# A change to a kernel

A Trainium2 kernel in raw Bass. Each change is traced through the code before it is run; then its result is given, and at the end why.

## The inputs

The reference program's inputs, by name, type and shape:

~~~text
L0_attn_x: float32 [8, 512, 128]
L0_attn_ln_w: float32 [128]
L0_attn_ln_b: float32 [128]
L0_attn_in_proj_w: float32 [128, 512]
L0_attn_conv_w: float32 [256, 4]
L0_attn_conv_b: float32 [256]
L0_attn_x_proj_w: float32 [256, 40]
L0_attn_dt_proj_w: float32 [8, 256]
L0_attn_dt_proj_b: float32 [256]
L0_attn_A_log: float32 [256, 16]
L0_attn_D_param: float32 [256]
L0_attn_out_proj_w: float32 [256, 128]
L0_attn_res_scale: float32 [1]
L0_ffn_router_w: float32 [128, 14]
L0_ffn_rms_w: float32 [14, 128]
L0_ffn_w1: float32 [14, 128, 256]
L0_ffn_w2: float32 [14, 256, 128]
L0_ffn_rms_w_s: float32 [2, 128]
L0_ffn_w1_s: float32 [2, 128, 256]
L0_ffn_w2_s: float32 [2, 256, 128]
L1_attn_w_q: float32 [128, 64]
L1_attn_w_k: float32 [128, 64]
L1_attn_w_v1: float32 [128, 64]
L1_attn_w_v2: float32 [64, 128]
L1_ffn_ln_scale: float32 [128]
L1_ffn_ln_bias: float32 [128]
L1_ffn_gate_w: float32 [8, 128]
L1_ffn_Wg: float32 [8, 128, 256]
L1_ffn_Wu: float32 [8, 128, 256]
L1_ffn_Wd: float32 [8, 256, 128]
L1_ffn_sWg: float32 [128, 256]
L1_ffn_sWu: float32 [128, 256]
L1_ffn_sWd: float32 [256, 128]
~~~

## The kernel

This version passes the check below. Parts that the changes do not touch are left out, as marked.

~~~python
import concourse.bass as bass
from concourse import mybir
from contextlib import ExitStack
def mamba_moe_attention_moe_kernel(nc: bass.Bass, A: dict, out: bass.AP):
    f32 = mybir.dt.float32
    bf16 = mybir.dt.bfloat16
    f32r = mybir.dt.float32r
    i32 = mybir.dt.int32
    ALU = mybir.AluOpType
    ACT = mybir.ActivationFunctionType
    AX = mybir.AxisListType
    P = 128
    NB, L, D = A["L0_attn_x"].shape
    TPB = L // P
    NT = NB * TPB
    NTOK = NB * L
    DI = A["L0_attn_D_param"].shape[0]
    NG = DI // P
    TAPS = A["L0_attn_conv_w"].shape[1]
    PAD = TAPS - 1
    NS = A["L0_attn_A_log"].shape[1]
# ... lines 22 to 26 left out
    HID = A["L0_ffn_w1"].shape[2]
# ... lines 28 to 33 left out
    TOPK1_EPS = 1e-5
    NEG = -1e30
    R = 512
    CAP = NTOK
    EXPERTS = (E0, E1)
# ... lines 39 to 45 stand in the diff
            return ctx.enter_context(nc.sbuf_tensor(name, shape, dt))
        def sem(name):
            return ctx.enter_context(nc.semaphore(name))
        x = sb("x", [P, NT, D])
        xT = sb("xT", [P, NB, PAD + L])
        with ExitStack() as during_blocks:
            wb_hi = during_blocks.enter_context(nc.sbuf_tensor("wb_hi", [P, 4, 3 * HID], f32r))
            wb_lo = during_blocks.enter_context(nc.sbuf_tensor("wb_lo", [P, 4, 3 * HID], f32r))
        big3 = sb("big3", [P, NG, NTOK])
        xm = big3
        ident = sb("ident", [P, P])
        cmask = sb("cmask", [P, P], bf16)
# ... lines 58 to 70 stand in the diff
        sm = sb("sm", [P, 20, NT])
# ... lines 72 to 75 left out
        cum = sb("cum", [P, E0], bf16)
# ... lines 77 to 82 stand in the diff
        wr = sb("wr", [P, E0])
# ... lines 84 to 91 left out
        with ExitStack() as early:
            dt = early.enter_context(nc.sbuf_tensor("softplus_dt", [P, NG, NTOK], f32))
            arena = early.enter_context(nc.sbuf_tensor("arena", [P, 40, L], f32))
            sel = early.enter_context(nc.sbuf_tensor("sel", [NS, NS, P], f32))
# ... lines 96 to 103 stand in the diff
        w_raw = sb("w_raw", [P, 4, 3 * HID])
        ws_raw = sb("ws_raw", [P, 4 * HID])
        ws_hi = sb("ws_hi", [P, 4 * HID], f32r)
# ... lines 107 to 113 stand in the diff
        x_hi = sb("x_hi", [P, 2, L], f32r)
        x_lo = sb("x_lo", [P, 2, L], f32r)
# ... lines 116 to 118 left out
        hv = sb("hv", [P, 2, L])
# ... lines 120 to 126 stand in the diff
        SPAN = (2, 1)
        GTS = [n * TPB for n in SPAN]
        NGRS = [NB // n for n in SPAN]
        SCRATCH, FIELD2, FIELD3, MASKS, BELOW = slice(0, 2), 2, 3, slice(4, 6), 6
        ps = [ctx.enter_context(nc.psum_tensor(f"ps{i}", [P, 2, L], f32)) for i in range(4)]
        lnw, lnb = cols[:, 0:1], cols[:, 1:2]
        convb = cols[:, 2:2 + NG]
        dtb = cols[:, 4:4 + NG]
        Dp = cols[:, 6:6 + NG]
# ... lines 136 to 142 stand in the diff
        dbxT = [arena[:, 4 + 2 * i:6 + 2 * i, :].rearrange("p h (q c) -> p (h q) c", c=DI) for i in range(3)]
# ... lines 144 to 149 left out
        TRB = [ps[0][:, j, :] for j in range(2)]
# ... lines 151 to 157 left out
        top1, top2, best2 = (sm[:, k, :] for k in (16, 17, 19))
        best1 = row_best
# ... lines 160 to 166 stand in the diff
        taps_in = sem("taps_in")
        shared_in = sem("shared_in")
        shared_split = sem("shared_split")
        rms_ready = sem("rms_ready")
        zeroed = sem("zeroed")
        stored = sem("stored")
        step = sem("step")
        step_act = sem("step_act")
        step_pool = sem("step_pool")
        phase_done = sem("phase_done")
# ... lines 177 to 201 stand in the diff
        W_BLK = (2 * HID, 3 * HID)
        def by_halves(t):
            return t.rearrange("p (b d) -> p b d", d=D)
        bc_d = nc.dram_tensor("bc_rows", (BC, NTOK), f32).ap()
# ... lines 206 to 218 left out
        smalls += [(vrows[0:1, :], vec("L0_attn_ln_w")), (vrows[1:2, :], vec("L0_attn_ln_b")),
# ... lines 220 to 222 left out
                   (rs, A["L0_attn_res_scale"].rearrange("(a o) -> a o", a=1).to_broadcast([P, 1])),
# ... lines 224 to 229 stand in the diff
                   (wqk[:, 0, :], A["L1_attn_w_q"]), (wqk[:, 1, :], A["L1_attn_w_k"]),
# ... lines 231 to 259 stand in the diff
                    first(b, b % 2)
                if 1 <= b <= NB:
                    second(b - 1, (b - 1) % 2)
                if b >= 2:
                    third(b - 2, b % 2)
# ... lines 265 to 275 stand in the diff
        def batch_at(k, j):
            return j if j < SHARED_FIRST[k] else j - NBLK[k]
        def job_of(k, i):
            return SHARED_FIRST[k] + i
        def start_of(k, j):
            blocks = min(max(j - SHARED_FIRST[k], 0), NBLK[k])
            return (j - blocks) * UNITS[k] + blocks * NH
# ... lines 283 to 285 left out
        def units(k):
            return start_of(k, jobs(k))
        def job_from(k, U):
            if not 0 <= U < units(k):
                return None
            j, q = unit(k, U)
            return None if q else j
        def job_until(k, U):
            if not 0 <= U < units(k):
                return None
            j = unit(k, U)[0]
            return j if start_of(k, j + 1) == U + 1 else None
        def at_least(eng, s, n):
            if n > 0:
                eng.wait_ge(s, n)
# ... lines 301 to 308 stand in the diff
        vs = [ring[:, 2 + j, :] for j in range(2)]
        pr = [ring[:, 4 + 4 * j:8 + 4 * j, :] for j in range(2)]
# ... lines 311 to 316 stand in the diff
            return 0 <= b < NB
# ... lines 318 to 321 left out
        @block.sync
# ... lines 323 to 329 stand in the diff
                sp.dma_start(x[:, w, :], x_d[:, w, :]).then_inc(x_in[h_], 16)
            for dst, src in smalls[1::2]:
                sp.dma_start(dst, src).then_inc(loaded, 16)
# ... lines 333 to 362 left out
            def experts(k):
# ... lines 364 to 366 left out
                def load_weights(i):
                    at_least(sp, s["w"], i - 3)
                    if k == 0:
                        at_least(sp, s["xl"], job_of(k, i - 4) + 1 if i >= 4 else 0)
                    e = sp.value_load(table[0:1, 0, i:i + 1], min_val=0, max_val=EXPERTS[k] - 1)
                    for c, name in enumerate(names):
                        dst = w_raw[:, i % 4, c * HID:(c + 1) * HID]
                        src = A[name][bass.ds(e, 1)]
                        if c < down:
                            sp.dma_start(dst, src.rearrange("o d h -> d (o h)")).then_inc(wt_in[i % 4], 16)
                        else:
                            sp.dma_start(by_halves(dst), src.rearrange("o (b p) d -> p (o b) d", p=P))\
                                .then_inc(wt_in[i % 4], 16)
                    if k == 0:
                        sp.dma_start(rw[:, i % 4:i % 4 + 1], A["L0_ffn_rms_w"][bass.ds(e, 1)].rearrange("o d -> d o"))\
                            .then_inc(wt_in[i % 4], 16)
                def by_tile(rows):
# ... lines 384 to 410 stand in the diff
                sp.dma_start(ws_raw[:, c * HID:(c + 1) * HID], A[name]).then_inc(shared_in, 16)
# ... lines 412 to 421 stand in the diff
        N_SMALL = 16 * len(smalls)
        @block.gpsimd
        def _(pool):
            n = [0]
            def link(ins):
                n[0] += 1
                ins.then_inc(step_pool, 1)
                pool.wait_ge(step_pool, n[0])
# ... lines 430 to 492 left out
            def split_weights(src, hi, lo, done):
                link(nc.gpsimd.tensor_copy(hi, src))
                nc.gpsimd.tensor_tensor(lo, src, hi, ALU.subtract).then_inc(done, 1)
            def send(k):
                GT = GTS[k]
                for G in range(NGRS[k]):
                    pool.wait_ge(ln[1 + 2 * k]["norm"], SPAN[k] * (G + 1))
                    pool.wait_ge(gt[k]["slot"], G + 1)
                    for t in range(G * GT, (G + 1) * GT):
                        for q in range(2):
                            pool.indirect_dma_start(
                                out=xs, out_offset=bass.IndirectOffsetOnAxis(ap=slot[:, q, t:t + 1], axis=0),
# ... lines 505 to 531 stand in the diff
            link(nc.gpsimd.iota(order[:, :], pattern=[[1, 32]], base=0, channel_multiplier=0,
                                allow_small_or_imprecise_dtypes=True))
            link(nc.gpsimd.tensor_scalar(region[:, :], order[:, 0:E0], float(CAP // P), None, ALU.mult))
            pool.sem_inc(consts, 1)
# ... lines 536 to 541 left out
            number_rows(0)
# ... lines 543 to 548 stand in the diff
            number_rows(1)
# ... lines 550 to 552 left out
        def _(act):
            n = [0]
            def link(ins):
                n[0] += 1
                ins.then_inc(step_act, 1)
                act.wait_ge(step_act, n[0])
            def evacuate(k, banks, scale=None, bias=None):
                s = ln[k]
# ... lines 561 to 567 stand in the diff
                    else:
                        high = xT_hi[:, bass.ds(b, 1), PAD:].rearrange("p o t -> p (o t)")
                        nc.scalar.activation(dst, banks[j], ACT.Identity, scale=scale, bias=bias)
                        nc.scalar.activation(high, banks[j], ACT.Identity, scale=scale,
                                             bias=bias).then_inc(s["xT"], 1)
                return one
# ... lines 574 to 587 left out
            barrier(act, 1)
# ... lines 589 to 606 stand in the diff
            link(nc.scalar.mul(Aneg[:, :, :], Aneg[:, :, :], -1.0))
            def softplus(b, j):
                act.wait_ge(pre["dtp"], b + 1)
                act.wait_ge(pre["dt"], b + 1 + 2)
# ... lines 611 to 623 stand in the diff
                nc.scalar.activation(bT[:, b % 2, :, :].rearrange("p q n -> p (q n)"), ps[3][:, 1, 0:TPB * NS], ACT.Copy)\
# ... lines 625 to 686 left out
            def moe(k):
# ... lines 688 to 722 left out
                def high_h(U):
                    act.wait_ge(s["um"], U + 1)
                    at_least(act, s["mm2"], U - 3)
                    nc.scalar.activation(h_hi[:, U % 4, :], hv[:, U % 2, :], ACT.Copy).then_inc(s["hi"], 1)
                def copy_y(j):
# ... lines 728 to 733 stand in the diff
# ... lines 734 to 736 left out
# ... lines 737 to 756 stand in the diff
# ... lines 757 to 804 left out
            for t in steps_of_attention():
# ... lines 806 to 826 left out
                if valid(t - 1):
# ... lines 828 to 838 stand in the diff
            def link(ins):
                n[0] += 1
                ins.then_inc(step, 1)
                dve.wait_ge(step, n[0])
# ... lines 843 to 922 left out
            def normalise(scale, b, j):
                s = ln[0]
                dve.wait_ge(s["tr"], b + 1)
                for q in range(TPB):
                    t = b * TPB + q
                    last = nc.vector.tensor_scalar(
                        rows0[:, j, q, :], x[:, bass.ds(t, 1), :].rearrange("p o d -> p (o d)"),
# ... lines 930 to 937 stand in the diff
                    dve.wait_ge(x_in[t // (NT // 2)], 16)
# ... lines 939 to 941 left out
            nc.vector.tensor_tensor(Wk_lo, Wk[:, :, :], Wk_hi, ALU.subtract).then_inc(pre["wk_lo"], 1)
# ... lines 943 to 946 left out
            def norm_and_residual(b, j):
                normalise(r2, b, j)
                for q in range(TPB):
                    t = b * TPB + q
                    xt = x[:, bass.ds(t, 1), :].rearrange("p o d -> p (o d)")
                    nc.vector.tensor_scalar(xt, xt, gain[:, bass.ds(t, 1)], shift[:, bass.ds(t, 1)],
                                            ALU.mult, ALU.add)
            def split(b, j):
# ... lines 955 to 963 stand in the diff
            def soft_dt(b, j):
                w = bass.ds(b * L, L)
                dve.wait_ge(pre["soft"], b + 1)
                own = lt[:, 2 * (j % 2):2 * (j % 2) + 2, :]
                for g in range(NG):
# ... lines 969 to 979 stand in the diff
# ... lines 980 to 1009 left out
                nc.vector.tensor_tensor(yT[b], yT[b], sz[b % 2], ALU.mult).then_inc(po["gated"], 1)
# ... lines 1011 to 1092 left out
            def take_counts(k):
                E = EXPERTS[k]
# ... lines 1095 to 1097 left out
            def lay_out(k):
# ... lines 1099 to 1117 left out
                nc.vector.scalar_tensor_tensor(out=table[:, 1, :], in0=own, scalar=float(CAP), in1=row,
# ... lines 1119 to 1139 stand in the diff
                    dve.wait_ge(blk_in[i % 3], 16 * (turn(k, 3, i) + 1))
# ... lines 1141 to 1143 left out
                def low_weights(i):
                    dve.wait_ge(s["wh"], i + 1)
                    nc.vector.tensor_tensor(wb_lo[:, i % 4, 0:W_BLK[k]], w_raw[:, i % 4, 0:W_BLK[k]],
# ... lines 1147 to 1153 stand in the diff
                    if i is None:
# ... lines 1155 to 1173 left out
                def token_rows(j):
                    dve.wait_ge(s["tr"], j + 1)
                    i = block_of(k, j)
                    if i is None:
                        b = batch_at(k, j)
# ... lines 1179 to 1189 stand in the diff
                            gate_h(U)
                        else:
                            low_h(U)
# ... lines 1193 to 1215 stand in the diff
                        last.then_inc(combined, 1)
            barrier(dve, 7)
# ... lines 1218 to 1249 left out
            for t in steps_of_attention():
                G = ranked(t)
# ... lines 1252 to 1273 left out
                    shifts(2, t + 3)
# ... lines 1275 to 1287 stand in the diff
                s = ln[0]
                pe.sem_inc(s["tr"], 2)
                def one(b, j):
                    pe.wait_ge(s["norm"], b + 1)
                    pe.wait_ge(s["xT"], b + 1)
                    for q in range(TPB):
                        last = nc.tensor.transpose(TRB[j][:, q * P:(q + 1) * P], rows0[:, j, q, :], ident[:, :])
                    last.then_inc(s["tr"], 1)
                return one
            def three(out_, w, hi, lo, start=True, stop=True):
                nc.tensor.matmul(out_, w[0], hi, start=start, stop=False)
                nc.tensor.matmul(out_, w[0], lo, start=False, stop=False)
                return nc.tensor.matmul(out_, w[1], hi, start=False, stop=stop)
# ... lines 1301 to 1307 left out
            barrier(pe, 1)
            pe.wait_ge(pre["wk_lo"], 1)
            def conv(b, j):
# ... lines 1311 to 1320 stand in the diff
                at_least(pe, pre["split"], b - 1)
                pe.wait_ge(pre["dtr"], b + 1)
# ... lines 1323 to 1328 left out
            pe.wait_ge(pre["xm"], NB + 2)
            pe.wait_ge(pre["dtr"], NB + 2)
            def project_dt(b, j):
# ... lines 1332 to 1344 stand in the diff
# ... lines 1345 to 1447 left out
            def count_group(k, G):
                E, GT = EXPERTS[k], GTS[k]
# ... lines 1450 to 1462 left out
            def count_all(k):
                E = EXPERTS[k]
# ... lines 1465 to 1611 left out
            for t in steps_of_attention():
                G = ranked(t)
# ... lines 1614 to 1639 left out
# ... lines 1640 to 1646 stand in the diff
# ... lines 1647 to 1664 left out
~~~

## The check

Each version is built for the chip and then run in the instruction-level simulator with its race detector on. The run must end, and the outputs must be finite and agree with the reference within bounds. A version can fail by a data race, a semaphore race, a deadlock, NaN or inf, wrong values, a read of memory that it has not written, or a refusal by the build. The simulator fills memory that was never written with NaN and refuses most reads of bytes that still belong to an earlier tile.

## Change 1, to the kernel above

~~~diff
--- before.py
+++ after.py
@@ -39,7 +39,8 @@
     NBLK = [(2 * NTOK + e * (R - 1)) // R for e in EXPERTS]
     ROWS = P * 576
     XR = D + 2
-    YROWS = 2 * 2 * NTOK
+    YSLOTS = 4
+    YROWS = 2 * NTOK
     ctx = ExitStack()
     with ctx:
         def sb(name, shape, dt=f32):
@@ -58,13 +59,14 @@
         identb = sb("identb", [P, P], bf16)
         eps = sb("eps", [P, 1])
         bT = sb("bT", [P, 2, TPB, NS])
-        Wk = sb("Wk", [P, TAPS, DI])
+        Wk = sb("Wk", [P, TAPS + 1, P])
         inw = sb("inw", [P, 2 * DI])
         xpw = sb("xpw", [P, NG, BC + RANK])
         dtw = sb("dtw", [RANK, DI])
         opw = sb("opw", [P, NG, D])
         cols = sb("cols", [P, 16])
         Aneg = sb("Aneg", [P, NG, NS])
+        tap_w = sb("tap_w", [P, TAPS])
         wqk = sb("wqk", [P, 3, KD])
         wv2 = sb("wv2", [KD, D])
         stats = sb("stats", [P, NT, 6])
@@ -77,6 +79,8 @@
         region = sb("region", [P, E0], bf16)
         gate = sb("gate", [P, 2, NT])
         slot = sb("slot", [P, 2, NT], i32)
+        PLACES = 2
+        back = sb("back", [P, 2, NT], i32)
         table = sb("table", [P, 2, 32], i32)
         rw = sb("rw", [P, 4])
         zero = sb("zero", [P, 4 * XR])
@@ -96,8 +100,8 @@
         ring = arena[:, 16:36, :]
         XW = NB * (PAD + L)
         with ExitStack() as before_dt:
-            c_hi = before_dt.enter_context(nc.sbuf_tensor("conv_hi", [P, XW + TAPS * DI], f32r))
-            c_lo = before_dt.enter_context(nc.sbuf_tensor("conv_lo", [P, XW + TAPS * DI], f32r))
+            c_hi = before_dt.enter_context(nc.sbuf_tensor("conv_hi", [P, XW + (TAPS + 1) * P], f32r))
+            c_lo = before_dt.enter_context(nc.sbuf_tensor("conv_lo", [P, XW + (TAPS + 1) * P], f32r))
         hx = sb("hx", [P, NT, XR])
         hrow, row_id, row_best = hx[:, :, 0:D], hx[:, :, D], hx[:, :, D + 1]
         late = sb("late", [P, 768])
@@ -107,7 +111,7 @@
         ws_lo = sb("ws_lo", [P, 4 * HID], f32r)
         x_blk = sb("x_blk", [P, 3, R // P, XR])
         dest = sb("dest", [P, 32, R // P], i32)
-        yb = sb("yb", [P, 4, R // P, D])
+        yb = sb("yb", [P, YSLOTS, R // P, D])
         order = late[:, E0 * NT:E0 * NT + 32]
         steps = late[:, E0 * NT + 32:E0 * NT + 32 + NB]
         cnt = late[:, 512:768].rearrange("p (r i) -> p r i", i=32)
@@ -120,7 +124,7 @@
         ya = sb("ya", [P, 2, L])
         tail = sb("tail", [P, 8 * NT * GW])
         yg = big3[:, :, :].rearrange("p g t -> p (g t)").rearrange("p (b t q d) -> p b t q d", t=TPB, q=2, d=D)
-        cwb = ring[:, 0:DI * TAPS // L, :].rearrange("p r t -> p (r t)").rearrange("p (c k) -> p c k", k=TAPS)
+        cwb = ring[:, 0:P * TAPS // L, :].rearrange("p r t -> p (r t)").rearrange("p (c k) -> p c k", k=TAPS)
         rows0 = ring[:, 18:20, :].rearrange("p j (q d) -> p j q d", d=D)
         xnt = ring[:, 14:16, :].rearrange("p j (q d) -> p j q d", d=D)
         gl0 = tail[:, :].rearrange("p (q t e) -> p q t e", t=NT, e=GW)
@@ -136,7 +140,7 @@
         lnsb = cols[:, 8:10]
         rs = rs_sb[:, :]
         xT_hi, xT_lo = (t[:, 0:XW].rearrange("p (b t) -> p b t", t=PAD + L) for t in (c_hi, c_lo))
-        Wk_hi, Wk_lo = (t[:, XW:XW + TAPS * DI].rearrange("p (k c) -> p k c", c=DI) for t in (c_hi, c_lo))
+        Wk_hi, Wk_lo = (t[:, XW:XW + (TAPS + 1) * P].rearrange("p (k c) -> p k c", c=P) for t in (c_hi, c_lo))
         R0, R1 = BC, BC + RANK
         av, lt, dtr, bc_out = ring[:, 0:4, :], ring[:, 4:8, :], ring[:, 8:8 + NB, :], ring[:, 16:18, :]
         dA = [arena[:, 2 * i:2 * i + 2, :] for i in range(2)]
@@ -160,7 +164,6 @@
         loaded = sem("loaded")
         consts = sem("consts")
         ZERO, IDENT, MASKED, TABLES = range(1, 5)
-        carried = sem("carried")
         made_pe, made_act = sem("made_pe"), sem("made_act")
         VECS, GATES, CONST, SCALES, SIDES, PRODUCTS = range(1, 7)
         x_in = [sem(f"x_in{k}") for k in range(2)]
@@ -177,25 +180,29 @@
         def sems(prefix, names):
             return {n: sem(f"{prefix}_{n}") for n in names.split()}
         ln = [sems(f"ln{k}", "mom root " * (k > 1) + "num " * (k > 0) + "norm tr xT") for k in range(4)]
-        pre = sems("pre", "wk wk_hi wk_lo x_lo conv xm xp dtr split dtp absd soft dsum dt")
+        pre = sems("pre", "wk wk_hi wk_lo x_lo conv xm xp dtr split dtp soft dt tap taps")
         bc_sent = [sem(f"bc_sent{k}") for k in range(2)]
         bc_got = [sem(f"bc_got{k}") for k in range(2)]
         cs_in = [sem(f"cs_in{k}") for k in range(4)]
         sc = sems("sc", "u bt btc ut utc da dbt dbx bb own scan hc ns y")
         po = sems("po", "z sz gated tr gc o add")
         gt = [sems(f"gt{k}", "lt hot prefix slot cum table" + " tk rz root" * k) for k in range(2)]
-        mo = [sems(f"mo{k}", "sent xt xh xl id wh w h hi lo mm2 ye tr te " + " g sil um" * k) for k in range(2)]
+        mo = [sems(f"mo{k}", "sent xt xh xl w h hi lo mm2 ye tr te " + " g sil um id wh" * k) for k in range(2)]
         combined = sem("combined")
-        gate_in, gate_exp = sem("gate_in"), sem("gate_exp")
+        gated, weighed = sem("gated"), sem("weighed")
+        FIRST_LOGITS, SECOND_LOGITS, SECOND_GATES = range(1, 4)
         blk_in = [sem(f"blk_in{i}") for i in range(3)]
         wt_in = [sem(f"wt_in{i}") for i in range(4)]
-        y_out = [sem(f"y_out{i}") for i in range(4)]
-        got = [sem(f"got{b}") for b in range(4)]
+        y_out = [sem(f"y_out{i}") for i in range(3)]
+        y_sent = [sem(f"y_sent{i}") for i in range(YSLOTS)]
+        y_in = [sem(f"y_in{i}") for i in range(3)]
+        got = [sem(f"got{b}") for b in range(3)]
         at = sems("at", "q qe v ve s mx p pt pts o add")
         block = ctx.enter_context(nc.Block())
         x_d = A["L0_attn_x"].rearrange("b (k p) d -> p (b k) d", p=P)
         out_d = out.rearrange("b (k p) d -> p (b k) d", p=P)
         xs = nc.dram_tensor("xs", (ROWS, XR), f32).ap()
+        ys = nc.dram_tensor("ys", (NBLK[0] * R, D), f32).ap()
         yd = nc.dram_tensor("yd", (YROWS, D), f32).ap()
         W1, W2 = slice(0, HID), slice(HID, 2 * HID)
         UP, DOWN = slice(HID, 2 * HID), slice(2 * HID, 3 * HID)
@@ -224,6 +231,7 @@
                    (Aneg[:, :, :], A["L0_attn_A_log"].rearrange("(g p) n -> p g n", p=P)),
                    (opw[:, :, :], A["L0_attn_out_proj_w"].rearrange("(g p) n -> p g n", p=P)),
                    (dtw[:, :], A["L0_attn_dt_proj_w"]),
+                   (tap_w[:, :], A["L0_attn_conv_w"][P:2 * P, :]),
                    (wr[:, :], A["L0_ffn_router_w"]),
                    (gwr[:, :], A["L1_ffn_gate_w"]),
                    (rmsr[0:E0, :], A["L0_ffn_rms_w"]), (rmsr[E0:E0 + E0S, :], A["L0_ffn_rms_w_s"]),
@@ -231,29 +239,15 @@
                    (wqk[:, 2, :], A["L1_attn_w_v1"]), (wv2[:, :], A["L1_attn_w_v2"])]
         xpw_d = A["L0_attn_x_proj_w"].rearrange("(g p) n -> p g n", p=P)
         smalls += [(xpw[:, :, 0:BC], xpw_d[:, :, RANK:RANK + BC]), (xpw[:, :, BC:], xpw_d[:, :, 0:RANK])]
-        BARRIERS = (1, 3, 4, 7, 8, 11, 12)
+        BARRIERS = (1, 3, 4, 7, 8, 11)
         def ended(n):
             return 3 * (1 + BARRIERS.index(n))
         def barrier(eng, n):
             eng.drain().then_inc(phase_done, 1)
             eng.wait_ge(phase_done, ended(n))
-        def fours(eng, one):
-            with eng.Fori(0, NB // 4) as i:
-                for j in range(4):
-                    one(i * 4 + j, j)
-        def thrice_skewed(eng, first, second, third):
-            first(0, 0)
-            first(1, 1)
-            second(0, 0)
-            with eng.Fori(0, NB // 2 - 1) as i:
-                for j in range(2):
-                    b = i * 2 + j
-                    first(b + 2, j)
-                    second(b + 1, 1 - j)
-                    third(b, j)
-            second(NB - 1, 1)
-            third(NB - 2, 0)
-            third(NB - 1, 1)
+        def fours(one):
+            for b in range(NB):
+                one(b, b % 4)
         def thrice_unrolled(first, second, third):
             for b in range(NB + 2):
                 if b < NB:
@@ -265,11 +259,13 @@
         UNITS = (4, 2)
         AHEAD = (3, 2)
         LOOK = (2, 1)
-        SEND_LAG = 4
-        Y_OUT = 16 * (R // P)
+        STORE_LAG = 6
+        Y_SENT = 16 * (R // P)
+        LOADS_AHEAD = 3
         def jobs(k):
             return NB + NBLK[k]
         SHARED_FIRST = (4, 4)
+        SUMMED_WITHIN = 4
         def block_of(k, j):
             i = j - SHARED_FIRST[k]
             return i if 0 <= i < NBLK[k] else None
@@ -301,8 +297,6 @@
         def turn(k, slots, i):
             before = 0 if k == 0 else (NBLK[0] + slots - 1 - i % slots) // slots
             return before + i // slots
-        def carry(eng):
-            eng.sem_inc(carried, 1)
         sz, gy = [[ring[:, r + 2 * j:r + 2 * j + 2, :] for j in range(2)] for r in (0, 4)]
         yT = [big3[:, :, b * L:(b + 1) * L] for b in range(NB)]
         qT = [ring[:, j, :] for j in range(2)]
@@ -311,6 +305,8 @@
         pt = ring[:, 12:14, :]
         w_qk, w_v = (ring[:, 16, r * P:(r + 1) * P] for r in range(2))
         wT = [ring[0:KD, 17, r * P:(r + 1) * P] for r in range(3)]
+        def by_scalar(b):
+            return range(2) if b % 2 else range(1, 2)
         def steps_of_attention():
             return range(-3, NB + 2)
         def valid(b):
@@ -323,7 +319,7 @@
         def _(sp):
             sp.dma_start(inw[:, :], A["L0_attn_in_proj_w"]).then_inc(taps_in, 16)
             sp.dma_start(cwb[:, :, :].rearrange("p c k -> p (c k)"),
-                         A["L0_attn_conv_w"].rearrange("(a c) k -> a (c k)", a=1).to_broadcast([P, DI * TAPS]))\
+                         A["L0_attn_conv_w"][0:P, :].rearrange("(a c) k -> a (c k)", a=1).to_broadcast([P, P * TAPS]))\
                 .then_inc(taps_in, 16)
             for h_ in range(2):
                 w = slice(h_ * NT // 2, (h_ + 1) * NT // 2)
@@ -384,27 +380,49 @@
                     return rows.rearrange("(q p) d -> p q d", p=P)
                 def load_rows(i):
                     at_least(sp, s["xt"], i - 2)
-                    at_least(sp, s["id"], i - 2)
+                    if k:
+                        at_least(sp, s["id"], i - 2)
                     r = sp.value_load(table[0:1, 1, i:i + 1], min_val=0, max_val=ROWS - R)
                     sp.dma_start(x_blk[:, i % 3, :, :], by_tile(xs[bass.ds(r, R), :])).then_inc(blk_in[i % 3], 16)
+                def store_rows(i):
+                    sp.wait_ge(s["te"], job_of(k, i) + 1)
+                    sp.dma_start(by_tile(ys[i * R:(i + 1) * R, :]), yb[:, i % 3, :, :])\
+                        .then_inc(y_out[i % 3], 16)
                 def load_outputs(b):
-                    if b >= 4:
-                        sp.wait_ge(combined, k * NB + b - 3)
-                    first = (k * NB + b) * 2 * L
+                    if b >= 3:
+                        sp.wait_ge(combined, NB + b - 2)
+                    first = b * 2 * L
                     src = yd[first:first + 2 * L, :].rearrange("(p j) d -> p (j d)", p=P)
-                    sp.dma_start(yg[:, b, :, :, :].rearrange("p t q d -> p (t q d)"), src).then_inc(got[b % 4], 16)
+                    sp.dma_start(yg[:, b, :, :, :].rearrange("p t q d -> p (t q d)"), src).then_inc(y_in[b % 3], 16)
                 sp.wait_ge(gt[k]["table"], 1)
                 for i in range(4):
                     load_weights(i)
                 sp.wait_ge(s["sent"], 16 * 2 * NT)
+                if k == 0:
+                    for i in range(NBLK[0] + STORE_LAG):
+                        if i < NBLK[0]:
+                            load_rows(i)
+                            if i >= 4:
+                                load_weights(i)
+                        if i >= STORE_LAG:
+                            store_rows(i - STORE_LAG)
+                    return
                 for i in range(NBLK[k]):
                     load_rows(i)
                     if i >= 4:
                         load_weights(i)
-                for i in range(NBLK[k], NBLK[k] + 4):
-                    sp.wait_ge(y_out[i % 4], Y_OUT * turn(k, 4, i))
+                for i in range(NBLK[k], NBLK[k] + YSLOTS):
+                    sp.wait_ge(y_sent[i % YSLOTS], Y_SENT * (i // YSLOTS))
                 for b in range(NB):
                     load_outputs(b)
+                    if b >= LOADS_AHEAD:
+                        store_result(b - LOADS_AHEAD)
+                for b in range(NB - LOADS_AHEAD, NB):
+                    store_result(b)
+            def store_result(c):
+                sp.wait_ge(combined, NB + c + 1)
+                w = slice(c * TPB, (c + 1) * TPB)
+                sp.dma_start(out_d[:, w, :], x[:, w, :]).then_inc(stored, 16)
             experts(0)
             sp.wait_ge(phase_done, ended(8))
             for c, name in enumerate(("L1_ffn_sWg", "L1_ffn_sWu")):
@@ -412,10 +430,6 @@
             sp.dma_start(by_halves(ws_raw[:, DOWN]), A["L1_ffn_sWd"].rearrange("(b p) d -> p b d", p=P))\
                 .then_inc(shared_in, 16)
             experts(1)
-            for c in range(NB):
-                sp.wait_ge(combined, NB + c + 1)
-                w = slice(c * TPB, (c + 1) * TPB)
-                sp.dma_start(out_d[:, w, :], x[:, w, :]).then_inc(stored, 16)
             sp.wait_ge(stored, 16 * NB)
         SHARED_IN = (16 * 2 * E0S, 16 * 2 * E0S + 16 * 3)
         W_IN = (16 * 3, 16 * 3)
@@ -505,27 +519,40 @@
                                 in_=hx[:, t, :], in_offset=None).then_inc(mo[k]["sent"], 16)
             def number_rows(k):
                 link(nc.gpsimd.iota(row_id.rearrange("p (b t) -> p b t", t=TPB), pattern=[[2 * L, NB], [2, TPB]],
-                                    base=k * 2 * NTOK, channel_multiplier=2 * TPB,
+                                    base=0 if k else 1 << 20, channel_multiplier=2 * TPB,
                                     allow_small_or_imprecise_dtypes=True))
             def experts(k):
                 s = mo[k]
                 n_ = W_BLK[k]
-                def low_weights(i):
-                    pool.wait_ge(s["wh"], i + 1)
-                    nc.gpsimd.tensor_tensor(wb_lo[:, i % 4, 0:n_], w_raw[:, i % 4, 0:n_], wb_hi[:, i % 4, 0:n_],
-                                            ALU.subtract).then_inc(s["w"], 1)
+                if k == 0:
+                    for i in range(NBLK[0]):
+                        pool.wait_ge(wt_in[i % 4], W_IN[0] * (turn(0, 4, i) + 1))
+                        if i >= 4:
+                            pool.wait_ge(s["mm2"], start_of(0, job_of(0, i - 4) + 1))
+                        split_weights(w_raw[:, i % 4, 0:n_], wb_hi[:, i % 4, 0:n_], wb_lo[:, i % 4, 0:n_], s["w"])
+                    return
                 def send_outputs(i):
                     pool.wait_ge(s["te"], job_of(k, i) + 1)
                     for q in range(R // P):
                         pool.indirect_dma_start(
                             out=yd, out_offset=bass.IndirectOffsetOnAxis(ap=dest[:, i, q:q + 1], axis=0),
-                            in_=yb[:, i % 4, q, :], in_offset=None, bounds_check=YROWS - 1,
-                            oob_is_err=False).then_inc(y_out[i % 4], 16)
-                for i in range(NBLK[k] + SEND_LAG):
-                    if k and i < NBLK[k]:
-                        low_weights(i)
-                    if i >= SEND_LAG:
-                        send_outputs(i - SEND_LAG)
+                            in_=yb[:, i % YSLOTS, q, :], in_offset=None, bounds_check=YROWS - 1,
+                            oob_is_err=False).then_inc(y_sent[i % YSLOTS], 16)
+                for i in range(NBLK[k]):
+                    send_outputs(i)
+            def fetch():
+                pool.wait_ge(gt[0]["table"], PLACES)
+                for i in range(NBLK[0], NBLK[0] + 3):
+                    pool.wait_ge(y_out[i % 3], 16 * (i // 3))
+                for b in range(NB):
+                    if b >= 3:
+                        pool.wait_ge(combined, b - 2)
+                    for q in range(2):
+                        for t in range(TPB):
+                            pool.indirect_dma_start(
+                                out=yg[:, b, t, q, :], out_offset=None, in_=ys[0:NBLK[0] * R, :],
+                                in_offset=bass.IndirectOffsetOnAxis(ap=back[:, q, b * TPB + t:b * TPB + t + 1], axis=0))\
+                                .then_inc(got[b % 3], 16)
             pool.wait_ge(phase_done, ended(4))
             link(nc.gpsimd.iota(steps[:, :], pattern=[[R, NB]], base=0, channel_multiplier=0,
                                 allow_small_or_imprecise_dtypes=True))
@@ -543,6 +570,7 @@
             pool.wait_ge(zeroed, 16 * 2 * NB)
             send(0)
             experts(0)
+            fetch()
             pool.wait_ge(shared_in, SHARED_IN[1])
             split_weights(ws_raw[:, 0:3 * HID], ws_hi[:, 0:3 * HID], ws_lo[:, 0:3 * HID], shared_split)
             pool.wait_ge(mo[0]["sent"], 16 * 2 * NT)
@@ -561,7 +589,6 @@
                 act.sem_inc(s["xT"], 2)
                 def one(b, j):
                     act.wait_ge(s["tr"], b + 1 + 2)
-                    carry(act)
                     dst = xT[:, bass.ds(b, 1), PAD:].rearrange("p o t -> p (o t)")
                     if scale is None:
                         nc.scalar.activation(dst, banks[j], ACT.Copy).then_inc(s["xT"], 1)
@@ -589,18 +616,28 @@
             act.sem_inc(pre["xm"], 2)
             def silu_conv(b, j):
                 act.wait_ge(pre["conv"], b + 1)
-                carry(act)
-                for g in range(NG):
-                    last = nc.scalar.activation(xm[:, g, bass.ds(b * L, L)], ps[1 + j][:, g, :], ACT.Silu,
-                                                bias=convb[:, g:g + 1])
-                last.then_inc(pre["xm"], 1)
+                nc.scalar.activation(xm[:, 1, b * L:(b + 1) * L], ps[1 + j][:, 1, :], ACT.Identity,
+                                     scale=tap_w[:, PAD:PAD + 1], bias=convb[:, 1:2]).then_inc(pre["tap"], 1)
+                nc.scalar.activation(xm[:, 0, b * L:(b + 1) * L], ps[1 + j][:, 0, :], ACT.Silu, bias=convb[:, 0:1])
+            def silu_taps(b):
+                act.wait_ge(pre["taps"], b + 1)
+                w = xm[:, 1, b * L:(b + 1) * L]
+                nc.scalar.activation(w, w, ACT.Silu).then_inc(pre["xm"], 1)
             act.sem_inc(pre["dtr"], 2)
             def copy_dt(b, j):
                 act.wait_ge(pre["xp"], b + 1)
-                carry(act)
                 nc.scalar.activation(dtr[0:RANK, bass.ds(b, 1), :].rearrange("p o t -> p (o t)"), ps[3][R0:R1, j, :],
                                      ACT.Copy).then_inc(pre["dtr"], 1)
-            thrice_skewed(act, evacuate(0, TRB, lnw, lnb), silu_conv, copy_dt)
+            take_columns_of = evacuate(0, TRB, lnw, lnb)
+            for b in range(NB + 3):
+                if b < NB:
+                    take_columns_of(b, b % 2)
+                if 1 <= b <= NB:
+                    silu_conv(b - 1, (b - 1) % 2)
+                if 3 <= b:
+                    copy_dt(b - 3, (b - 3) % 2)
+                if 2 <= b <= NB + 1:
+                    silu_taps(b - 2)
             nc.scalar.preload_act_table_set("natural_log_exp_and_others")
             act.wait_ge(loaded, N_SMALL)
             link(nc.scalar.activation(Aneg[:, :, :], Aneg[:, :, :], ACT.Exp))
@@ -611,13 +648,11 @@
                 a, own = (t[:, 2 * (j % 2):2 * (j % 2) + 2, :] for t in (av, lt))
                 for g in range(NG):
                     last = nc.scalar.activation(a[:, g, :], ps[j][:, g, :], ACT.Abs, bias=dtb[:, g:g + 1])
-                last.then_inc(pre["absd"], 1)
-                act.wait_ge(pre["absd"], b * 2 + 1)
-                nc.scalar.activation(a, a, ACT.Exp, scale=-1.0).then_inc(pre["absd"], 1)
-                act.wait_ge(pre["absd"], b * 2 + 2)
+                link(last)
+                link(nc.scalar.activation(a, a, ACT.Exp, scale=-1.0))
                 nc.scalar.activation(own, a, ACT.Ln, bias=1.0)\
                     .then_inc(pre["soft"], 1)
-            fours(act, softplus)
+            fours(softplus)
             barrier(act, 3)
             def token_major_u(b):
                 act.wait_ge(sc["bt"], b + 1)
@@ -728,6 +763,12 @@
                     act.wait_ge(s["mm2"], start_of(k, j + 1))
                     at_least(act, s["tr"], j - 1)
                     nc.scalar.activation(ya[:, j % 2, :], ps[3][:, 0, :], ACT.Copy).then_inc(s["ye"], 1)
+                def output_rows(j):
+                    act.wait_ge(s["tr"], j + 1)
+                    i = block_of(k, j)
+                    at_least(act, y_sent[i % YSLOTS], Y_SENT * (i // YSLOTS))
+                    nc.scalar.activation(yb[:, i % YSLOTS, :, :].rearrange("p q d -> p (q d)"), ps[3][:, 1, :],
+                                         ACT.Copy).then_inc(s["te"], 1)
                 high_x(0)
                 for U in range(units(k) + 3):
                     if U < units(k):
@@ -737,20 +778,38 @@
                     j = job_from(k, U + LOOK[k] + 1)
                     if j is not None:
                         high_x(j)
-                    j = job_from(k, U + LOOK[k] + 2 + k)
-                    if j is not None and block_of(k, j) is not None:
+                    j = job_from(k, U + LOOK[k] + 2)
+                    if k and j is not None and block_of(k, j) is not None:
                         high_weights(block_of(k, j))
                     j = job_until(k, U - 2)
                     if j is not None:
                         copy_y(j)
+                    j = job_until(k, U - 3)
+                    if k and j is not None and block_of(k, j) is not None:
+                        output_rows(j)
+                    if k and 0 <= U - units(k) + 3 < SUMMED_WITHIN:
+                        weigh_outputs(U - units(k) + 3)
+                if k:
+                    for b in range(SUMMED_WITHIN, NB):
+                        weigh_outputs(b)
             barrier(act, 7)
             moe(0)
             barrier(act, 8)
             def weigh(k):
-                act.wait_ge(gate_in, k + 1)
+                act.wait_ge(gated, SECOND_LOGITS if k else FIRST_LOGITS)
                 nc.scalar.activation(top2, top2, ACT.Exp)
                 Z = gl0[:, BELOW, :, 0:EXPERTS[k]]
-                nc.scalar.activation(Z, Z, ACT.Exp).then_inc(gate_exp, 1)
+                nc.scalar.activation(Z, Z, ACT.Exp).then_inc(weighed, 1)
+            def weigh_outputs(b):
+                if b == 0:
+                    act.wait_ge(gated, SECOND_GATES)
+                act.wait_ge(y_in[b % 3], 16 * (b // 3 + 1))
+                for q in by_scalar(b):
+                    for i in range(TPB):
+                        t = b * TPB + i
+                        last = nc.scalar.activation(yg[:, b, i, q, :], yg[:, b, i, q, :], ACT.Copy,
+                                                    scale=gate[:, q, t:t + 1])
+                last.then_inc(weighed, 1)
             def inverse_root(out_, square, scale, done):
                 link(nc.scalar.activation(out_, square, ACT.Ln, scale=scale, bias=eps[:, 0:1]))
                 nc.scalar.activation(out_, out_, ACT.Exp, scale=-0.5).then_inc(done, 1)
@@ -828,11 +887,9 @@
                     take_columns(3, t - 1)
                 if valid(t + 2):
                     take_v(t + 2)
+            weigh(1)
             barrier(act, 11)
             moe(1)
-            barrier(act, 12)
-            nc.scalar.preload_act_table_set("natural_log_exp_and_others")
-            weigh(1)
         @block.vector
         def _(dve):
             n = [0]
@@ -930,8 +987,9 @@
                         mu[:, bass.ds(t, 1)], scale[:, bass.ds(t, 1)], ALU.subtract, ALU.mult)
                 last.then_inc(s["norm"], 1)
             dve.wait_ge(taps_in, 32)
+            nc.vector.tensor_copy(Wk[:, TAPS, :], inw[:, P:DI])
             for k in range(TAPS):
-                last = nc.vector.tensor_tensor(Wk[:, k, :], inw[:, 0:DI], cwb[:, :, k], ALU.mult)
+                last = nc.vector.tensor_tensor(Wk[:, k, :], inw[:, 0:P], cwb[:, :, k], ALU.mult)
             last.then_inc(pre["wk"], 1)
             for t in range(NT):
                 if t % (NT // 2) == 0:
@@ -955,9 +1013,21 @@
                 dve.wait_ge(pre["xp"], b + 1)
                 at_least(dve, bc_sent[j], 16 * (b // 2))
                 nc.vector.tensor_copy(bc_out[0:BC, j, :], ps[3][0:BC, j, :]).then_inc(pre["split"], 1)
+            def earlier_taps(b, j):
+                dve.wait_ge(pre["tap"], b + 1)
+                for d_ in range(1, TAPS):
+                    w = xm[:, 1, b * L + d_:(b + 1) * L]
+                    last = nc.vector.scalar_tensor_tensor(out=w, in0=ps[1 + j][:, 1, 0:L - d_],
+                                                          scalar=tap_w[:, PAD - d_:PAD - d_ + 1], in1=w,
+                                                          op0=ALU.mult, op1=ALU.add)
+                    if d_ < PAD:
+                        link(last)
+                last.then_inc(pre["taps"], 1)
             for b in range(NB + 3):
                 if b < NB:
                     norm_and_residual(b, b % 2)
+                if 2 <= b <= NB + 1:
+                    earlier_taps(b - 2, b % 2)
                 if b >= 3:
                     split(b - 3, (b - 3) % 2)
             dve.sem_inc(pre["dt"], 4)
@@ -969,11 +1039,10 @@
                     last = nc.vector.scalar_tensor_tensor(out=dt[:, g, w], in0=ps[j][:, g, :],
                                                           scalar=dtb[:, g:g + 1], in1=own[:, g, :],
                                                           op0=ALU.add, op1=ALU.add)
-                last.then_inc(pre["dsum"], 1)
-                dve.wait_ge(pre["dsum"], b + 1)
+                link(last)
                 nc.vector.tensor_tensor(dt[:, :, w], dt[:, :, w], own, ALU.max)\
                     .then_inc(pre["dt"], 1)
-            fours(dve, soft_dt)
+            fours(soft_dt)
             barrier(dve, 3)
             def own_input(N):
                 b = N // NS
@@ -1119,21 +1188,37 @@
                                                op0=ALU.mult, op1=ALU.add)
                 link(nc.vector.tensor_scalar(cnt[:, 2, :], own, -1.0, float(GW), ALU.mult, ALU.add))
                 nc.vector.tensor_scalar(table[:, 0, :], own, float(E - 1), None, ALU.min).then_inc(s["table"], 1)
+                if k == 0:
+                    begin = cnt[:, 2, 0:E]
+                    link(nc.vector.tensor_tensor(begin, ends, blocks, ALU.subtract))
+                    link(nc.vector.tensor_scalar(begin, begin, float(R), None, ALU.mult))
+                    link(nc.vector.scalar_tensor_tensor(out=begin, in0=order[:, 0:E], scalar=-float(CAP), in1=begin,
+                                                        op0=ALU.mult, op1=ALU.add))
+                    moved = gl0[:, SCRATCH, :, 0:E]
+                    off = sm[:, 12:14, :]
+                    link(nc.vector.tensor_tensor(
+                        moved, gl0[:, MASKS, :, 0:E],
+                        begin.unsqueeze(1).unsqueeze(1).to_broadcast([P, 2, NT, E]), ALU.mult))
+                    link(nc.vector.tensor_reduce(off, moved, op=ALU.add, axis=AX.X))
+                    nc.vector.tensor_tensor(back[:, :, :], off, sm[:, 10:12, :], ALU.add).then_inc(s["table"], 1)
             def weigh(k, eps):
                 E, s = EXPERTS[k], gt[k]
                 Z = gl0[:, BELOW, :, 0:E]
                 if k == 0:
                     nc.vector.tensor_tensor(top2, top2, gain, ALU.mult)
                     nc.vector.tensor_tensor(Z, Z, gain.unsqueeze(2).to_broadcast([P, NT, E]), ALU.mult)\
-                        .then_inc(gate_in, 1)
-                else:
-                    dve.sem_inc(gate_in, 1)
-                dve.wait_ge(gate_exp, k + 1)
+                        .then_inc(gated, 1)
+                dve.wait_ge(weighed, k + 1)
                 link(nc.vector.tensor_reduce(t0, Z, op=ALU.add, axis=AX.X))
                 link(nc.vector.scalar_tensor_tensor(out=t0, in0=t0, scalar=eps, in1=top2, op0=ALU.mult, op1=ALU.add))
                 link(nc.vector.tensor_scalar(t0, t0, 1.0, None, ALU.add))
                 link(nc.vector.reciprocal(gate[:, 0, :], t0))
-                link(nc.vector.tensor_tensor(gate[:, 1, :], gate[:, 0, :], top2, ALU.mult))
+                last = nc.vector.tensor_tensor(gate[:, 1, :], gate[:, 0, :], top2, ALU.mult)
+                if k:
+                    last.then_inc(gated, 1)
+                    dve.wait_ge(gated, SECOND_GATES)
+                else:
+                    link(last)
             def moe(k):
                 s = mo[k]
                 def destinations(i):
@@ -1147,7 +1232,7 @@
                                             wb_hi[:, i % 4, 0:W_BLK[k]], ALU.subtract).then_inc(s["w"], 1)
                 def low_x(j):
                     i = block_of(k, j)
-                    if i is not None:
+                    if k and i is not None:
                         destinations(i)
                     dve.wait_ge(s["xh"], j + 1)
                     hi, lo = x_hi[:, j % 2, :], x_lo[:, j % 2, :]
@@ -1179,11 +1264,13 @@
                         xb = x[:, b * TPB:(b + 1) * TPB, :].rearrange("p t d -> p (t d)")
                         last = nc.vector.tensor_tensor(xb, xb, ps[3][:, 1, :], ALU.add)
                     else:
-                        at_least(dve, y_out[i % 4], Y_OUT * turn(k, 4, i))
-                        last = nc.vector.tensor_copy(yb[:, i % 4, :, :].rearrange("p q d -> p (q d)"), ps[3][:, 1, :])
+                        at_least(dve, y_out[i % 3], 16 * (i // 3))
+                        last = nc.vector.tensor_copy(yb[:, i % 3, :, :].rearrange("p q d -> p (q d)"), ps[3][:, 1, :])
                     last.then_inc(s["te"], 1)
                 low_x(0)
                 lay_out(k)
+                if k:
+                    weigh(1, TOPK1_EPS)
                 for U in range(units(k) + AHEAD[k] + 2):
                     if U < units(k):
                         if k:
@@ -1193,23 +1280,35 @@
                     if k and 1 <= U <= units(k):
                         low_h(U - 1)
                     j = job_from(k, U + LOOK[k] + 2)
-                    if k == 0 and j is not None and block_of(k, j) is not None:
+                    if k and j is not None and block_of(k, j) is not None:
                         low_weights(block_of(k, j))
                     j = job_from(k, U + LOOK[k] + 1)
                     if j is not None:
                         low_x(j)
                     j = job_until(k, U - 1 - AHEAD[k])
-                    if j is not None:
+                    if j is not None and (k == 0 or block_of(k, j) is None):
                         token_rows(j)
+                    if k and 0 <= U - units(k) + 2 < SUMMED_WITHIN:
+                        combine(1, U - units(k) + 2)
+                if k:
+                    for b in range(SUMMED_WITHIN, NB):
+                        combine(1, b)
             def combine(k, b):
-                s = mo[k]
-                dve.wait_ge(got[b % 4], 16 * (2 * k + b // 4 + 1))
+                if k == 0:
+                    dve.wait_ge(got[b % 3], 16 * 2 * TPB * (b // 3 + 1))
+                else:
+                    dve.wait_ge(y_in[b % 3], 16 * (b // 3 + 1))
+                w = slice(b * TPB, (b + 1) * TPB)
                 for q in range(2):
-                    for i in range(TPB):
-                        t = b * TPB + i
-                        last = nc.vector.scalar_tensor_tensor(out=x[:, t, :], in0=yg[:, b, i, q, :],
-                                                              scalar=gate[:, q, t:t + 1], in1=x[:, t, :],
-                                                              op0=ALU.mult, op1=ALU.add)
+                    if k and q in by_scalar(b):
+                        dve.wait_ge(weighed, 2 + b + 1)
+                        last = nc.vector.tensor_tensor(x[:, w, :], x[:, w, :], yg[:, b, :, q, :], ALU.add)
+                    else:
+                        for i in range(TPB):
+                            t = b * TPB + i
+                            last = nc.vector.scalar_tensor_tensor(out=x[:, t, :], in0=yg[:, b, i, q, :],
+                                                                  scalar=gate[:, q, t:t + 1], in1=x[:, t, :],
+                                                                  op0=ALU.mult, op1=ALU.add)
                     if q == 0:
                         link(last)
                     else:
@@ -1275,13 +1374,10 @@
                 if valid(t):
                     add_attention(t)
                     statistics(3, t)
+            dve.sem_inc(gated, 1)
             take_counts(1)
             barrier(dve, 11)
             moe(1)
-            barrier(dve, 12)
-            weigh(1, TOPK1_EPS)
-            for b in range(NB):
-                combine(1, b)
         @block.tensor
         def _(pe):
             def transposes():
@@ -1311,10 +1407,10 @@
                 pe.wait_ge(pre["x_lo"], b + 1)
                 pe.wait_ge(pre["xm"], b + 1)
                 for g in range(NG):
-                    for k in range(TAPS):
-                        xh, xl = (t[:, bass.ds(b, 1), k:k + L].rearrange("p o t -> p (o t)") for t in (xT_hi, xT_lo))
-                        last = three(ps[1 + j][:, g, :], [t[:, k, g * P:(g + 1) * P] for t in (Wk_hi, Wk_lo)], xh, xl,
-                                     k == 0, k == TAPS - 1)
+                    for k in range(PAD * g, TAPS):
+                        xh, xl = (t[:, b, k:k + L] for t in (xT_hi, xT_lo))
+                        last = three(ps[1 + j][:, g, :], [t[:, TAPS if g else k, :] for t in (Wk_hi, Wk_lo)], xh, xl,
+                                     k == PAD * g, k == TAPS - 1)
                 last.then_inc(pre["conv"], 1)
             def project_x(b, j):
                 pe.wait_ge(pre["xm"], b + 1 + 2)
@@ -1332,13 +1428,12 @@
                 pe.wait_ge(pre["dt"], b + 1)
                 if j == 3:
                     pe.wait_ge(pre["split"], NB)
-                carry(pe)
                 for g in range(NG):
                     last = nc.tensor.matmul(ps[j][:, g, :], dtw[:, g * P:(g + 1) * P],
                                             dtr[0:RANK, bass.ds(b, 1), :].rearrange("p o t -> p (o t)"),
                                             start=True, stop=True)
                 last.then_inc(pre["dtp"], 1)
-            fours(pe, project_dt)
+            fours(project_dt)
             pe.wait_ge(consts, MASKED)
             barrier(pe, 3)
             def accumulate(out_, in_, first_):
@@ -1640,7 +1735,6 @@
             barrier(pe, 11)
             pe.wait_ge(shared_split, 2)
             moe(1)
-            barrier(pe, 12)
 _IN_ORDER = ['L0_attn_x', 'L0_attn_ln_w', 'L0_attn_ln_b', 'L0_attn_in_proj_w', 'L0_attn_conv_w', 'L0_attn_conv_b',
              'L0_attn_x_proj_w', 'L0_attn_dt_proj_w', 'L0_attn_dt_proj_b', 'L0_attn_A_log', 'L0_attn_D_param',
              'L0_attn_out_proj_w', 'L0_attn_res_scale', 'L0_ffn_router_w', 'L0_ffn_rms_w', 'L0_ffn_w1', 'L0_ffn_w2',
~~~

### Trace

1. Hunks in order.
- `YSLOTS = 4`; `yd` halves to `2*NTOK` rows; new DRAM `ys`.
- `Wk`, `c_hi`, `c_lo`, `cwb` shrink to `TAPS+1` blocks of P columns; new `tap_w`, `back`.
- Semaphores: `carried`, `absd`, `dsum` go; new `tap`, `taps`, `gated`, `weighed`, `y_sent`, `y_in`; `y_out` and `got` become 3; `id`, `wh` only for k=1.
- Barrier 12 goes; `fours` is unrolled; `thrice_skewed` goes.
- SP: `store_rows` into `ys` (k=0); `store_result` interleaved with `load_outputs`.
- Pool: `split_weights` for k=0, `fetch` gathers `ys` into `yg`; the sends lose their lag.
- ACT: `silu_conv` split, `silu_taps`, a new loop, `output_rows`, `weigh_outputs`; `weigh(1)` moves before barrier 11.
- DVE: `earlier_taps`, `back`, `combine` inside `moe(1)`.
- PE: group 1 of `conv` uses block `TAPS` alone.

2. Values of the conv. For g=1, `range(PAD*g, TAPS)` is k=PAD only, so start and stop are both true, and the window `PAD:PAD+L` is unshifted. ACT writes `tap_w[PAD]*ps + convb`. DVE adds `tap_w[PAD-d_]*ps[0:L-d_]` at offset `d_`, which is the causal sum. `Wk[:, TAPS, :]` is written before the instruction that raises `pre["wk"]`. The numbers agree.

3. PSUM `ps[1+j]`, group 1. Does PE overwrite it while DVE reads? `conv(b)` waits `xm >= b+1`; with the preload of 2 that is `silu_taps(b-2)`, which waited `taps >= b-1`, the end of `earlier_taps(b-2)`. Closed by that chain. ACT's Identity read ends before `tap` rises and DVE waits on `tap`. The Silu of group 0 can overlap DVE, but on the other half. With `R // P` tiles of D columns filling `ps[3][:, 1, :]`, L is 512, so each half is its own 2 KiB bank.

4. `xm[:, 0, ...]`: the Silu carries no increment. `silu_taps(b)` follows on ACT's strict FIFO queue and its increment covers the read in `project_x`. The in-place read in `silu_taps` waits on `taps`, which follows `tap`. Ordered.

5. Deadlock in the pre loops. ACT trip b: `take_columns(b)`, `silu_conv(b-1)`, `copy_dt(b-3)`, `silu_taps(b-2)`. PE trip b: `transposes(b)`, `conv(b-1)`, `project_x(b-2)` by `thrice_unrolled`, if PE uses it; that call is left out. `project_x(b-2)` needs `silu_taps(b-2)`, ACT trip b. Before it ACT needs `tr(b)` and `conv(b-1)` (PE trip b, earlier) and `xp(b-3)` (PE trip b-1). `earlier_taps(b-2)` in DVE trip b needs `tap` from ACT trip b-1. `split(b-3)` needs `xp` from PE trip b-1. `conv(b-1)` needs `silu_taps(b-3)`, ACT trip b-1. No cycle. `j = b % 2` equals `(b-2) % 2`.

6. `softplus`, `soft_dt`: `link` replaces each increment-and-wait pair one for one.

7. Weights, k=0. Pool waits `wt_in >= W_IN[0]*(turn+1)`, with `W_IN[0] = 48`; SP issues `len(names)` DMAs plus `rw`. Two units of HID (`W_BLK[0] = 2*HID`) plus `rw` give three DMAs, 48. Slot reuse waits `mm2` to the end of the job of block i-4. `w` rises once per block. For k=1 the first four slots follow barriers 8 and 11. DVE's `low_weights(i)` sits at the step `U+LOOK+2`, as does ACT's `high_weights`.

8. `store_rows`, lag 6, three `yb` slots. SP order: `load_rows(6)`, `load_weights(6)`, `store_rows(0)`. DVE's `token_rows` of block 3 waits `y_out[0] >= 16`, which needs `load_rows(6)` to pass `xt >= 4` and `load_weights(6)` to pass `w >= 3` and `xl` of block 2. Generally the store of i needs the transposes of block i+3, and `token_rows(i+3)` comes after them on DVE. The transposes need x slot release by `low_x` of earlier jobs, all ahead of that wait. No cycle.

9. `fetch`. `table` for k=0 counts 1, then `back` makes 2 = `PLACES`. `16*(i//3)` for i in NBLK..NBLK+2 counts every store per slot. `got[b%3]`: 2*TPB gathers per batch; batch b+3 waits `combined >= b+1`, so each wait value is a full count. `back = (ends-blocks)*R - e*CAP + slot`; whether `sm[:, 10:12]` holds the float slot and `sm[:, 12:14]` is free is in left-out lines. `begin` overwrites `cnt[:, 2]` after a `link`; the unlinked `table[:, 0]` instruction reads only `own`.

10. `te`, k=1, now has two producers: DVE for shared jobs, ACT for blocks. Can `te >= job_of(i)+1` be met by different increments? Jobs 0 to 3 are DVE's, blocks ACT's, the rest DVE's again. If PE's transpose for job j+1 waits `te >= j+1` before reusing `ps[3][:, 1, :]`, the increments form one chain through `tr`. The single bank demands that wait; the line is left out.

11. `y_sent`. `output_rows` waits `Y_SENT*(i//4)`, all sends of block i-4. The sends of block i wait on `te`, after that wait. Full counts only. SP's final waits cover all four slots.

12. `gated` and `weighed`. `gated`: 1 in `weigh(0)`, 2 by `sem_inc`, 3 after the gates. ACT's `weigh(1)` reads `top2` and `Z` after `gated >= 2`. That increment is sequencer-only; the Trainium skill, PSUM — Partial Sum Buffer, warns such an increment fires at dispatch, not completion. The order therefore rests on whether DVE had waited for the last writers of `top2` and `Z`, or for a later compute instruction of its own; before, the drains of barriers 11 and 12 covered them. Those lines are left out. `weighed`: 1, 2, then b+3, matching `2+b+1`. `weigh(1)` on DVE waits 2, given before barrier 11.

13. Combining inside `moe(1)`. ACT calls `weigh_outputs(0)` at U = units-3 and blocks on `y_in`, which needs every send, hence the last `output_rows`. With NB = 8 (`got` once counted `2*k`) four shared jobs, 4*NH units, follow the last block, whose `output_rows` comes at U = units-4*NH+2. For NH = 2 that is units-6, before the block point. DVE's `combine(1,0)` at units-2 needs `weighed >= 3`, ACT step units-3. `weigh_outputs(1)`, `(2)` need no combine; `(3)` at U = units needs `combine(0)`. Acyclic.

14. Is `x` complete before the store? Batches 0 to 3 (`SUMMED_WITHIN = 4`) had their `token_rows` in jobs 0 to 3. The last job's `token_rows` runs at U = units+2, inside `range(units+4)`; `combine(4)` follows. `combine(7)` reads `x` written by `token_rows` with `combine(3)`'s `link` or the links of 4 to 6 between. Even batches: DVE reads q=0 while ACT scales q=1, disjoint bytes.

15. `y_in[b%3]` now has two waiters. `load_outputs(b+3)` waits `combined`, which follows `weighed >= b+3`, after ACT's wait. `store_result(b-3)` asks the same count as `load_outputs(b)`. NB stores reach `16*NB`. `yg` loads follow `combine(0)` through barrier 11 and the sends.

16. No printed line gives a fault. The riskiest accesses are ACT's `weigh(1)` behind `sem_inc(gated)`, not closable from the printed lines, and DVE's PSUM read in `earlier_taps`, closed by `pe.wait_ge(pre["xm"], b + 1)`. A race is the likeliest failure; a pass is forecast.

Verdict before the run: it passes the check (chance of passing: 66 in 100).

### Result

The version passed the check. It also gave the right result on a Trainium2 chip.

## Why change 1 passed

A near version read memory that it had not written, or went out of bounds:

~~~text
RuntimeError: Attempt to read data for sbuf tensor Wk (id: 16) accessed memory that's partially uninitialized
~~~

From that version to this one:

~~~diff
--- before.py
+++ after.py
@@ -60,5 +60,5 @@
         eps = sb("eps", [P, 1])
         bT = sb("bT", [P, 2, TPB, NS])
-        Wk = sb("Wk", [P, TAPS, DI])
+        Wk = sb("Wk", [P, TAPS + 1, P])
         inw = sb("inw", [P, 2 * DI])
         xpw = sb("xpw", [P, NG, BC + RANK])
@@ -101,6 +101,6 @@
         XW = NB * (PAD + L)
         with ExitStack() as before_dt:
-            c_hi = before_dt.enter_context(nc.sbuf_tensor("conv_hi", [P, XW + TAPS * DI], f32r))
-            c_lo = before_dt.enter_context(nc.sbuf_tensor("conv_lo", [P, XW + TAPS * DI], f32r))
+            c_hi = before_dt.enter_context(nc.sbuf_tensor("conv_hi", [P, XW + (TAPS + 1) * P], f32r))
+            c_lo = before_dt.enter_context(nc.sbuf_tensor("conv_lo", [P, XW + (TAPS + 1) * P], f32r))
         hx = sb("hx", [P, NT, XR])
         hrow, row_id, row_best = hx[:, :, 0:D], hx[:, :, D], hx[:, :, D + 1]
@@ -141,5 +141,5 @@
         rs = rs_sb[:, :]
         xT_hi, xT_lo = (t[:, 0:XW].rearrange("p (b t) -> p b t", t=PAD + L) for t in (c_hi, c_lo))
-        Wk_hi, Wk_lo = (t[:, XW:XW + TAPS * DI].rearrange("p (k c) -> p k c", c=DI) for t in (c_hi, c_lo))
+        Wk_hi, Wk_lo = (t[:, XW:XW + (TAPS + 1) * P].rearrange("p (k c) -> p k c", c=P) for t in (c_hi, c_lo))
         R0, R1 = BC, BC + RANK
         av, lt, dtr, bc_out = ring[:, 0:4, :], ring[:, 4:8, :], ring[:, 8:8 + NB, :], ring[:, 16:18, :]
@@ -988,7 +988,7 @@
                 last.then_inc(s["norm"], 1)
             dve.wait_ge(taps_in, 32)
-            nc.vector.tensor_copy(Wk[:, PAD, P:], inw[:, P:DI])
+            nc.vector.tensor_copy(Wk[:, TAPS, :], inw[:, P:DI])
             for k in range(TAPS):
-                last = nc.vector.tensor_tensor(Wk[:, k, 0:P], inw[:, 0:P], cwb[:, :, k], ALU.mult)
+                last = nc.vector.tensor_tensor(Wk[:, k, :], inw[:, 0:P], cwb[:, :, k], ALU.mult)
             last.then_inc(pre["wk"], 1)
             for t in range(NT):
@@ -1410,5 +1410,5 @@
                     for k in range(PAD * g, TAPS):
                         xh, xl = (t[:, b, k:k + L] for t in (xT_hi, xT_lo))
-                        last = three(ps[1 + j][:, g, :], [t[:, k, g * P:(g + 1) * P] for t in (Wk_hi, Wk_lo)], xh, xl,
+                        last = three(ps[1 + j][:, g, :], [t[:, TAPS if g else k, :] for t in (Wk_hi, Wk_lo)], xh, xl,
                                      k == PAD * g, k == TAPS - 1)
                 last.then_inc(pre["conv"], 1)
~~~

The change stops folding the taps of group 1 into the weights, so that group needs one weight block instead of `TAPS`. Each byte of `Wk` that is read must then still have a writer. With `Wk = sb("Wk", [P, TAPS + 1, P])` all blocks do: `tensor_tensor(Wk[:, k, :], inw[:, 0:P], cwb[:, :, k], ALU.mult)` fills 0 to `TAPS-1`, and `tensor_copy(Wk[:, TAPS, :], inw[:, P:DI])` fills the last. `Wk_hi` and `Wk_lo` shrink to match, and `t[:, TAPS if g else k, :]` picks the block.

The near version kept `[P, TAPS, DI]` but wrote only `Wk[:, k, 0:P]` and `Wk[:, PAD, P:]`. Columns `P:` of taps 0 to `PAD-1` stayed unwritten. Its matmuls avoid them, since g=1 uses k=`PAD` alone. The split does not: `tensor_tensor(Wk_lo, Wk[:, :, :], Wk_hi, ALU.subtract)` reads the whole tensor. The message names `Wk` but no instruction; the reader is likely this line or the left-out copy into `Wk_hi`. The same line stands in the kernel before the change, where `Wk[:, k, :]` was written over `0:DI`.

The rule comes from the message: an operand that a copy or a subtract like these reads must be written over its whole range, whether or not the result is used. On a chip the stale columns would likely feed no matmul (not run). The passing version also ran correctly on a chip.

The trace in hindsight. The near version's hazard was only half closed: step 2 named the writer of `Wk[:, TAPS, :]` and checked the tap sum, but never set the writes against the whole-tensor read `Wk[:, :, :]`. Steps 3 to 5 carried the ordering argument.

Step 14 is false at "`combine(3)`'s `link`": `combine(1, 3)` runs at U = units+1, before the last `token_rows` at units+2. The links in `combine` 4 to 6 give the order.

Step 13 is false at "4*NH units": `start_of` gives a shared job `UNITS[k]` units and a block `NH`. The four trailing shared jobs take 4*`UNITS[1]` = 8 units, so the last `output_rows` comes at U = units-6 whatever NH is, and the conclusion stands. Step 1 is false for `cwb`: it shrinks to `P * TAPS` elements, not to `TAPS+1` blocks.

Steps 5, 7, 9, 10 and 12 rested on left-out lines. L = 512 (step 3) and NB = 8 (step 13) were inferred. The pass settles the doubts on `back`, `te` and `gated` for the check; the chip run gave right values.

To carry over. When a change writes only part of a tensor that was formerly filled whole, list every reader of it, the hi/lo split included, and compare each read range with the union of the writes.
